# A change to a kernel

A Trainium2 kernel in raw Bass. Each change is traced through the code before it is run; then its result is given, and at the end why.

## The inputs

The reference program's inputs, by name, type and shape:

~~~text
x: float32 [32, 256, 64]
adj: float32 [32, 256, 256]
L0_gnn_W_pre: float32 [128, 64]
L0_gnn_b_pre: float32 [64]
L0_gnn_W_post: float32 [832, 64]
L0_gnn_b_post: float32 [64]
~~~

## The kernel

This version passes the check below.

~~~python
from contextlib import ExitStack
import numpy as np
import concourse.bass as bass
from concourse import mybir
F32 = mybir.dt.float32
F32R = mybir.dt.float32r
BF16 = mybir.dt.bfloat16
ALU = mybir.AluOpType
ACT = mybir.ActivationFunctionType
AX = mybir.AxisListType
P = 128
B, N, D = 32, 256, 64
H = N // P
K = 5
S = 2 ** K
ROWS = 2 * S
TILES = P // ROWS
GH = -(-P // K)
G = H * GH
R = G // TILES
PAD = GH * K
RH = R // H
FILLS = R // 2
TFILLS = -(-R // 4)
J = 3
AVG_D_LOG = 4.86
EPS = 1e-05
EMPTY = -1e9
CH = 4
CHUNKS = B // CH
TAB = K - 1 + H
STATS = 9
PE_ORDER = "L ms H adj | L H sums | L H x | L H z0 | L T H z1 | L H pq q | L T H | L T H | L T H | L T H | L T H | L T H | L H"
ACT_ORDER = "start ms adj up1 H | uv H | H x | H | T H z | H pq | T H | T H | T H sq | T H std root | T H | T H up0 | H"
DVE_ORDER = "| take | take | take | take | take | take tab | take tab | take tab | take tab | take tab rec | take tab | take fa fb"
STORE_LAG = 6
DEG_SMALL = 4
LOOP_FIRST, UNROLL = 8, 4
LOOP_TRIPS = (B - LOOP_FIRST) // UNROLL
def constants():
    sign = np.zeros((P, RH, TILES, 2, S), np.float32)
    for g in range(GH):
        for i in range(min(K, P - K * g)):
            for s in range(S):
                sign[K * g + i, g // TILES, g % TILES, :, s] = 1.0 if s >> i & 1 else -1.0
    bias = np.array([[1.0 - bin(s % S).count("1")] for s in range(P)], np.float32)
    return np.eye(P, dtype=np.float32), sign.reshape(P, -1), bias
def pna_layer(nc, x, adj, w_pre, b_pre, w_post, b_post, ident_in, sign_in, bias_in, out):
    with ExitStack() as ctx:
        def sb(name, shape, dt=F32):
            return ctx.enter_context(nc.sbuf_tensor(name, shape, dt))
        def sem(name):
            return ctx.enter_context(nc.semaphore(name))
        ident = sb("ident", [P, P])
        ident_r = sb("ident_r", [P, P], F32R)
        sign_f = sb("sign_f", [P, RH, P])
        sign = sb("sign", [P, RH, P], BF16)
        hot_bias = sb("hot_bias", [P, 1])
        w_pq = sb("w_pq", [D + 1, 2 * D])
        w_qq = sb("w_qq", [D, 2 * D])
        w_pT = sb("w_pT", [D, D + 1])
        w_fold = sb("w_fold", [D, 2, J, D])
        w_sum = sb("w_sum", [D, J, D])
        w_x = sb("w_x", [D + 1, J, D])
        w_x0 = sb("w_x0", [D + 1, D])
        w_ms = sb("w_ms", [P, J, D])
        w_mx = sb("w_mx", [P, J, D])
        w_mean = sb("w_mean", [P, 3, J])
        adj_all = sb("adj_all", [P, 2, CH, H, N])
        deg = sb("deg", [P, B * H])
        deg1 = sb("deg1", [P, B * H])
        deg_safe = sb("deg_safe", [P, B * H])
        deg_inv = sb("deg_inv", [P, B * H])
        deg_part = sb("deg_part", [P, B * H])
        scaler = sb("scaler", [P, B * H, 2])
        x_in = [sb(f"x_in{i}", [P, H, D]) for i in range(2)]
        adj_in = [sb(f"adj_in{i}", [P, H, N]) for i in range(2)]
        adjT = [sb(f"adjT{i}", [P, H, N]) for i in range(2)]
        mask = [sb(f"mask{i}", [P, H, N], BF16) for i in range(2)]
        xT = [sb(f"xT{i}", [D + 1, H, PAD]) for i in range(4)]
        pq = [sb(f"pq{i}", [P, H, 3, D]) for i in range(2)]
        table = [sb(f"table{i}", [P, G, S]) for i in range(2)]
        parts = [sb(f"parts{i}", [P, G, 2, S], F32R) for i in range(2)]
        tableT = [sb(f"tableT{i}", [P, R, P], F32R) for i in range(2)]
        hot = [sb(f"hot{i}", [P, R, N], F32R) for i in range(2)]
        acc = [sb(f"acc{i}", [P, 2, 2, N]) for i in range(2)]
        folded = sb("folded", [P, 2, N])
        best = [sb(f"best{i}", [P, N]) for i in range(2)]
        uv = [sb(f"uv{i}", [P, H, 2, D]) for i in range(2)]
        pool_a = sb("pool_a", [P, H, D])
        pool_b = sb("pool_b", [P, H, D])
        pool_c = sb("pool_c", [P, H, D])
        var = [sb(f"var{i}", [P, H, D]) for i in range(2)]
        ms = [sb(f"ms{i}", [P, H, 2, D]) for i in range(2)]
        msT = [sb(f"msT{i}", [P, H, P]) for i in range(4)]
        z = [sb(f"z{i}", [P, H, J, D]) for i in range(2)]
        zs = sb("zs", [P, H, 2, D])
        y1 = sb("y1", [P, H, D])
        y = [sb(f"y_out{i}", [P, H, D]) for i in range(2)]
        y_sq = sb("y_sq", [P, H, D])
        sumsq = sb("sumsq", [P, 2, H])
        root = sb("root", [P, 2, H])
        rstd = sb("rstd", [P, 2, H])
        result = [sb(f"result{i}", [P, H, D]) for i in range(2)]
        eps_col = sb("eps_col", [P, 1])
        ps_main = [ctx.enter_context(nc.psum_tensor(f"ps_main{i}", [P, 2, 2, N], F32)) for i in range(2)]
        ps_hot = [ctx.enter_context(nc.psum_tensor(f"ps_hot{i}", [P, 2, N], F32)) for i in range(2)]
        ps_fold = (ps_hot[0][0:D, 0, 0:D + 1], ps_hot[1][0:D + 1, 0, 0:J * D])
        ps_a = ctx.enter_context(nc.psum_tensor("ps_a", [P, 4 * P], F32))
        ps_b = ctx.enter_context(nc.psum_tensor("ps_b", [P, 4 * P], F32))
        s_const = sem("early_constants_loaded")
        s_const_late = sem("late_constants_loaded")
        s_x = [sem(f"x_loaded{i}") for i in range(2)]
        s_adj = [sem(f"adj_loaded{i}") for i in range(2)]
        s_all = [sem(f"adj_chunk_loaded{i}") for i in range(2)]
        s_out = [sem(f"stored{i}") for i in range(2)]
        s_fill = sem("fills_done")
        s_setup = sem("setup_step")
        s_setup_pe = sem("setup_pe")
        s_signs = sem("signs_ready")
        s_deg = sem("deg_step")
        s_log = sem("log_ready")
        s_adjT_ps = sem("adjT_in_psum")
        s_xT_ps = sem("xT_in_psum")
        s_q_ps = sem("q_in_psum")
        s_pq_ps = sem("pq_in_psum")
        s_tabT_ps = sem("tableT_in_psum")
        s_hot_ps = sem("hot_in_psum")
        s_sum_ps = sem("sums_in_psum")
        s_msT_ps = sem("msT_in_psum")
        s_z_ps = sem("z_in_psum")
        s_round = sem("round_in_psum")
        s_adjT = sem("adjT_ready")
        s_xT = sem("xT_ready")
        s_p = sem("p_ready")
        s_pq = sem("pq_ready")
        s_tabT = sem("tableT_ready")
        s_hot = sem("hot_ready")
        s_uv = sem("uv_ready")
        s_std = sem("std_ready")
        s_msT = sem("msT_ready")
        s_acc0 = sem("acc_started")
        s_z = sem("z_copied")
        s_sq = sem("sumsq_ready")
        s_root = sem("root_ready")
        s_tab = sem("table_step")
        s_upper = sem("upper_parts_ready")
        s_acc = sem("acc_step")
        s_fold = sem("fold_step")
        s_rstd = sem("rstd_ready")
        s_go_x = sem("go_x_transposes")
        s_go_mask = sem("go_mask")
        s_go_var = sem("go_var")
        s_mask = sem("mask_ready")
        s_lower = sem("lower_parts_ready")
        s_stat = sem("stats_step")
        s_y = sem("y_step")
        s_res = sem("result_ready")
        def wait(eng, s, value):
            if not isinstance(value, int) or value > 0:
                eng.wait_ge(s, value)
        def half(b, c):
            return 8 * b + (16 - 8 * (c % 2))
        def hot_fills(f):
            return range(sum(HOT_SLOTS[:f]), sum(HOT_SLOTS[:f + 1]))
        pe_slots = [x.split() for x in PE_ORDER.split("|")]
        act_slots = [x.split() for x in ACT_ORDER.split("|")]
        dve_slots = [x.split() for x in DVE_ORDER.split("|")]
        flat = [x for sl in pe_slots for x in sl]
        def fills_before(name):
            return flat[:flat.index(name)].count("T")
        def t_after(f, name):
            where = [i for i, x in enumerate(flat) if x == "T"][f]
            return flat.index(name) < where
        STAGE = {"q": 0, "sums": 1, "ms": 2 if any("ms" in sl for sl in pe_slots[:6]) else 1, "z0": 3}
        SEM = {"q": (s_tab, TAB), "sums": (s_uv, 1), "ms": (s_msT, 1), "z0": (s_z, 1)}
        def free_b(b, name):
            for other in STAGE:
                if other != name or 1:
                    v = b + STAGE[name] - STAGE[other] + (1 if flat.index(other) < flat.index(name) else 0)
                    if isinstance(v, int):
                        v = min(v, B)
                    sm, k = SEM[other]
                    wait(nc.tensor, sm, k * v)
        def at(s, n):
            return isinstance(s, int) and s == n
        def steps(eng, one_step):
            def has(s):
                return "".join(n for i, n in enumerate("PQMZ") if 0 <= s - i < B)
            for s in range(LOOP_FIRST):
                one_step(s, s % 4, has(s))
            with eng.Fori(0, LOOP_TRIPS) as i:
                for u in range(UNROLL):
                    one_step(UNROLL * i + (LOOP_FIRST + u), u, "PQMZ")
            for s in range(B, B + 3):
                one_step(s, s % 4, has(s))
        x_rows = x.rearrange("b (p t) d -> b p t d", t=H)
        adj_rows = adj.rearrange("b (p t) m -> b p t m", t=H)
        out_rows = out.rearrange("b (p t) d -> b p t d", t=H)
        post = w_post[D:, :].rearrange("(j k d) o -> k d j o", j=J, k=4)
        EARLY, LATE = 6, 9
        FILLED = 13
        SET_UP = 21
        DEG_FIRST = 1 + DEG_SMALL
        DEG_ALL = CHUNKS + 2 * DEG_SMALL
        block = ctx.enter_context(nc.Block())
        @block.sync
        def _(sp):
            def load(b, c):
                wait(sp, s_adjT_ps, b - 1)
                sp.dma_start(adj_in[c % 2][:], adj_rows[b]).then_inc(s_adj[c % 2], 16)
                wait(sp, s_xT_ps, b - 1)
                sp.dma_start(x_in[c % 2][:], x_rows[b]).then_inc(s_x[c % 2], 16)
            early = [
                (ident[:], ident_in),
                (w_qq[:, 0:D], w_pre[D:2 * D, :]), (w_pq[0:D, 0:D], w_pre[0:D, :]),
                (w_pq[0:D, D:2 * D], w_pre[D:2 * D, :]), (w_pq[D:D + 1, 0:D], b_pre.rearrange("(a d) -> a d", a=1)),
                (hot_bias[:], bias_in),
            ]
            late = [
                (sign_f[:].rearrange("p r c -> p (r c)"), sign_in),
                (w_x0[0:D, :], w_post[0:D, :]), (w_x0[D:D + 1, :], b_post.rearrange("(a d) -> a d", a=1)),
                (w_ms[0:D, :, :], post[0]), (w_ms[D:2 * D, :, :], post[3]),
                (w_mx[0:D, :, :], post[1]), (w_mx[D:2 * D, :, :], post[2]),
                (w_fold[:, 0, :, :], post[1]), (w_fold[:, 1, :, :], post[2]),
            ]
            assert (len(early), len(late)) == (EARLY, LATE)
            def load_chunk(c):
                if c >= 2:
                    sp.wait_ge(s_deg, 1 if c == 2 else 1 + DEG_SMALL + c - 2)
                sp.dma_start(adj_all[:, c % 2], adj_rows[CH * c:CH * c + CH].rearrange("b p t m -> p b t m")) \
                    .then_inc(s_all[c % 2], 16)
            sp.dma_start(*early[0]).then_inc(s_const, 16)
            load(0, 0)
            for dst, src in early[1:]:
                sp.dma_start(dst, src).then_inc(s_const, 16)
            sp.dma_start(*late[0]).then_inc(s_const_late, 16)
            load_chunk(0)
            load(1, 1)
            for dst, src in late[1:]:
                sp.dma_start(dst, src).then_inc(s_const_late, 16)
            for c in range(1, CHUNKS):
                load_chunk(c)
                if c in (3, 5):
                    load((c + 1) // 2, (c + 1) // 2)
            def store(b, c):
                wait(sp, s_res, b + 1)
                sp.dma_start(out_rows[b], result[c % 2][:]).then_inc(s_out[c % 2], 16)
            for b in range(UNROLL, 2 * UNROLL):
                load(b, b % 4)
                if b >= STORE_LAG:
                    store(b - STORE_LAG, (b - STORE_LAG) % 4)
            with sp.Fori(0, B // UNROLL - 2) as i:
                for u in range(UNROLL):
                    load(UNROLL * i + (2 * UNROLL + u), u)
                    store(UNROLL * i + (2 * UNROLL + u - STORE_LAG), (u - STORE_LAG) % 4)
            for b in range(B - STORE_LAG, B):
                store(b, b % 4)
            for c in range(2):
                sp.wait_ge(s_out[c], 16 * B // 2)
        @block.tensor
        def _(pe):
            def fold_p():
                pe.transpose(ps_fold[0], w_pq[:, 0:D], ident[0:D + 1, 0:D + 1]).then_inc(s_setup_pe, 1)
                pe.wait_ge(s_setup, 2)
                pe.matmul(ps_fold[1], w_pT[:], w_sum[:].rearrange("d j o -> d (j o)"), start=True, stop=True) \
                    .then_inc(s_setup_pe, 1)
            def adj_transposes(b, c):
                wait(pe, s_adj[c % 2], half(b, c))
                wait(pe, s_pq, b)
                wait(pe, s_tabT, TFILLS * (b - 1) + fills_before("adj"))
                for k in range(H):
                    for t in range(H):
                        last = pe.transpose(ps_a[:, (k * H + t) * P:(k * H + t + 1) * P],
                                            adj_in[c % 2][:, t, k::H], ident[:])
                last.then_inc(s_adjT_ps, 1)
            def x_transposes(b, c):
                wait(pe, s_x[c % 2], half(b, c))
                wait(pe, s_adjT, b + 1)
                wait(pe, s_tabT, TFILLS * (b - 1) + fills_before("x"))
                pe.sem_inc(s_go_x, 1)
                for t in range(H):
                    last = pe.transpose(ps_a[0:D, t * P:(t + 1) * P], x_in[c % 2][:, t, :], ident[:])
                last.then_inc(s_xT_ps, 1)
            def q_rows(b, c):
                wait(pe, s_xT, b + 1)
                free_b(b, "q")
                pe.matmul(ps_b[:, 0:H * PAD], w_qq[:], xT[c % 4][0:D].rearrange("d t m -> d (t m)"),
                          start=True, stop=True).then_inc(s_q_ps, 1)
            def pq_nodes(b, c):
                wait(pe, s_xT, b + 1)
                wait(pe, s_tabT, TFILLS * (b - 1) + fills_before("pq"))
                for t in range(H):
                    last = pe.matmul(ps_a[:, t * P:(t + 1) * P], xT[c % 4][:, t, 0:P], w_pq[:], start=True, stop=True)
                last.then_inc(s_pq_ps, 1)
            def hot_rows(b, c, f):
                wait(pe, s_hot, FILLS * b + f - 1)
                for r in range(2 * f, 2 * f + 2):
                    last = pe.matmul(ps_hot[(c + f) % 2][:, r % 2, :], sign[:, r % RH, :], mask[c % 2][:, r // RH, :],
                                     start=True, stop=True)
                last.then_inc(s_hot_ps, 1)
            def table_transposes(b, c, f, has):
                wait(pe, s_lower, H * b + (1 if 4 * (f + 1) <= RH else H))
                if "P" in has:
                    if t_after(f, "pq"):
                        wait(pe, s_pq, b + 2)
                    elif t_after(f, "x"):
                        wait(pe, s_xT, b + 2)
                    elif t_after(f, "adj"):
                        wait(pe, s_adjT, b + 2)
                wait(pe, s_tabT, TFILLS * b + f)
                for r in range(4 * f, min(4 * f + 4, R)):
                    last = pe.transpose(ps_a[:, (r % 4) * P:(r % 4 + 1) * P].bitcast(F32R),
                                        parts[c % 2][:, TILES * r:TILES * r + TILES].rearrange("p g a s -> p (g a s)"),
                                        ident_r[:])
                last.then_inc(s_tabT_ps, 1)
            def neighbour_sums(b, c):
                wait(pe, s_adjT, b + 1)
                wait(pe, s_pq, b + 1)
                free_b(b, "sums")
                for t in range(H):
                    for k in range(H):
                        last = pe.matmul(ps_b[:, t * P:(t + 1) * P], adjT[c % 2][:, k, t * P:(t + 1) * P],
                                         pq[c % 2][:, k, 1:3, :].rearrange("p a d -> p (a d)"),
                                         start=(k == 0), stop=(k == H - 1))
                last.then_inc(s_sum_ps, 1)
            def look_up(b, c, f):
                if f == 2:
                    wait(pe, s_acc0, b + 1)
                elif f > 2:
                    wait(pe, s_acc, (FILLS - 1) * b + f - 2)
                else:
                    wait(pe, s_acc, (FILLS - 1) * (b - 1) + FILLS - 2 + f)
                wait(pe, s_hot, FILLS * b + f + 1)
                if f % 2 == 0:
                    wait(pe, s_tabT, TFILLS * b + f // 2 + 1)
                for r in range(2 * f, 2 * f + 2):
                    for j in range(TILES):
                        rows = slice(ROWS * j, ROWS * (j + 1))
                        last = pe.matmul(ps_main[(c + f) % 2][:, j, r % 2, :], tableT[c % 2][rows, r, :],
                                         hot[c % 2][rows, r, :], start=True, stop=True)
                last.then_inc(s_round, 1)
            def ms_transposes(b, c, more):
                wait(pe, s_std, b + 1)
                free_b(b, "ms")
                for t in range(H):
                    last = pe.transpose(ps_b[:, t * P:(t + 1) * P], ms[c % 2][:, t].rearrange("p a d -> p (a d)"), ident[:])
                last.then_inc(s_msT_ps, 1)
            def z_nodes(b, c, t, has):
                if t == 0:
                    free_b(b, "z0")
                    wait(pe, s_fold, 2 * (b + 1))
                zt = ps_b[:, t * J * D:(t + 1) * J * D]
                pe.matmul(zt, xT[c % 4][:, t, 0:P], w_x[:].rearrange("d j o -> d (j o)"), start=True, stop=False)
                pe.matmul(zt, msT[c % 4][:, t, :], w_ms[:].rearrange("d j o -> d (j o)"), start=False, stop=False)
                last = pe.matmul(zt, best[c % 2][:, t * P:(t + 1) * P], w_mx[:].rearrange("d j o -> d (j o)"),
                                 start=False, stop=True)
                if t == H - 1:
                    last.then_inc(s_z_ps, 1)
            def one_step(s, c, has):
                p, q, m, n = s, s - 1, s - 2, s - 3
                if at(s, 1):
                    pe.wait_ge(s_signs, 2)
                    pe.wait_ge(s_setup, 3)
                if at(s, 3):
                    pe.wait_ge(s_setup, SET_UP)
                nt = nh = 0
                for f in range(FILLS):
                    for x in pe_slots[f]:
                        if x == "L" and "M" in has:
                            look_up(m, c - 2, f)
                        if x == "T":
                            if "Q" in has:
                                table_transposes(q, c - 1, nt, has)
                            nt += 1
                        if x == "H":
                            if "Q" in has:
                                if nh == 0:
                                    wait(pe, s_mask, s)
                                hot_rows(q, c - 1, nh)
                            nh += 1
                        if x == "sums" and "Q" in has:
                            neighbour_sums(q, c - 1)
                        if x == "adj" and "P" in has:
                            adj_transposes(p, c)
                        if x in ("z0", "z1") and "Z" in has:
                            z_nodes(n, c - 3, int(x[1]), has)
                        if x == "x" and "P" in has:
                            x_transposes(p, c)
                        if x == "pq" and "P" in has:
                            pq_nodes(p, c)
                        if x == "q" and "P" in has:
                            q_rows(p, c)
                        if x == "ms" and "M" in has and f < 6:
                            ms_transposes(m, c - 2, "Q" in has)
                        if x == "ms" and "Q" in has and f > 6:
                            ms_transposes(q, c - 1, "Q" in has)
                assert (nt, nh) == (TFILLS, FILLS)
                if at(s, 0):
                    fold_p()
            pe.wait_ge(s_const, 16 * EARLY)
            pe.wait_ge(s_fill, FILLED)
            steps(pe, one_step)
        @block.scalar
        def _(act):
            def adjT_copy(b, c):
                wait(act, s_adjT_ps, b + 1)
                wait(act, s_sum_ps, b - 1)
                wait(act, s_mask, b - 1)
                nc.scalar.activation(adjT[c % 2][:].rearrange("p k n -> p (k n)"), ps_a[:], ACT.Copy).then_inc(s_adjT, 1)
            def xT_copy(b, c):
                wait(act, s_xT_ps, b + 1)
                wait(act, s_z_ps, b - 3)
                nc.scalar.activation(xT[c % 4][0:D, :, 0:P], ps_a[0:D, 0:H * P].rearrange("p (t m) -> p t m", t=H),
                                     ACT.Copy).then_inc(s_xT, 1)
            def pq_copy(b, c):
                wait(act, s_pq_ps, b + 1)
                wait(act, s_sum_ps, b - 1)
                wait(act, s_stat, STATS * (b - 1))
                src = ps_a[:, 0:H * P].rearrange("p (t a d) -> p t a d", t=H, a=2)
                nc.scalar.activation(pq[c % 2][:, :, 0:2, :], src, ACT.Copy).then_inc(s_p, 1)
                nc.scalar.activation(pq[c % 2][:, :, 2, :], src[:, :, 1, :], ACT.Square).then_inc(s_pq, 1)
            def hot_copy(b, c, f):
                wait(act, s_hot_ps, FILLS * b + f + 1)
                if f == 0:
                    wait(act, s_round, FILLS * (b - 1))
                nc.scalar.activation(hot[c % 2][:, 2 * f:2 * f + 2, :], ps_hot[(c + f) % 2][:], ACT.Relu,
                                     bias=hot_bias[:, 0:1]).then_inc(s_hot, 1)
            def tableT_copy(b, c, f):
                wait(act, s_tabT_ps, TFILLS * b + f + 1)
                n = min(4, R - 4 * f)
                nc.scalar.activation(tableT[c % 2][:, 4 * f:4 * f + n, :],
                                     ps_a[:, 0:n * P].rearrange("p (r m) -> p r m", m=P), ACT.Copy).then_inc(s_tabT, 1)
            def uv_copy(b, c):
                wait(act, s_sum_ps, b + 1)
                wait(act, s_stat, STATS * (b - 1))
                for t in range(H):
                    last = nc.scalar.activation(uv[c % 2][:, t].rearrange("p a d -> p (a d)"), ps_b[:, t * P:(t + 1) * P],
                                                ACT.Copy, scale=deg_inv[:, bass.ds(H * b + t, 1)])
                last.then_inc(s_uv, 1)
            def std_root(b, c):
                wait(act, s_stat, STATS * (b + 1))
                nc.scalar.activation(ms[c % 2][:, :, 1, :], var[c % 2][:], ACT.Sqrt, bias=eps_col[:, 0:1]) \
                    .then_inc(s_std, 1)
            def msT_copy(b, c):
                wait(act, s_msT_ps, b + 1)
                wait(act, s_z_ps, b - 3)
                nc.scalar.activation(msT[c % 4][:].rearrange("p t n -> p (t n)"), ps_b[:, 0:H * P], ACT.Copy) \
                    .then_inc(s_msT, 1)
            def upper_parts(b, c, k):
                wait(act, s_tab, TAB * b + K + k)
                wait(act, s_tabT_ps, TFILLS * (b - 1))
                g = slice(GH * k, GH * (k + 1))
                nc.scalar.activation(parts[c % 2][:, g, 0, :], table[c % 2][:, g, :], ACT.Copy) \
                    .then_inc(s_upper, 1)
            def start_acc(b, c):
                wait(act, s_round, FILLS * b + 1)
                wait(act, s_fold, 2 * (b - 1))
                nc.scalar.activation(acc[c % 2][:], ps_main[c % 2][:], ACT.Copy).then_inc(s_acc0, 1)
            def z_copy(b, c):
                wait(act, s_z_ps, b + 1)
                wait(act, s_y, 3 * (b - 1))
                nc.scalar.activation(z[c % 2][:].rearrange("p t j o -> p (t j o)"), ps_b[:, 0:H * J * D], ACT.Copy) \
                    .then_inc(s_z, 1)
            def square_sums(b, c):
                wait(act, s_y, 3 * (b + 1))
                wait(act, s_root, b - 1)
                for t in range(H):
                    nc.scalar.activation(y_sq[:, t, :], y[c % 2][:, t, :], ACT.Square, accum_out=sumsq[:, c % 2, t:t + 1]) \
                        .then_inc(s_sq, 1)
            def norm_root(b, c):
                wait(act, s_sq, H * (b + 1))
                wait(act, s_rstd, b - 1)
                nc.scalar.activation(root[:, c % 2, :], sumsq[:, c % 2, :], ACT.Sqrt, bias=eps_col[:, 0:1],
                                     scale=1.0 / D).then_inc(s_root, 1)
            def logs():
                wait(act, s_deg, DEG_ALL)
                nc.scalar.activation(scaler[:, :, 0], deg1[:], ACT.Ln).then_inc(s_log, 1)
            def one_step(s, c, has):
                p, q, m, n = s, s - 1, s - 2, s - 3
                if at(s, 1):
                    act.wait_ge(s_const_late, 16 * LATE)
                    nc.scalar.activation(ident_r[:], ident[:], ACT.Copy).then_inc(s_signs, 1)
                    nc.scalar.activation(sign[:], sign_f[:], ACT.Copy).then_inc(s_signs, 1)
                if at(s, 3):
                    logs()
                nt = nh = 0
                for f in range(FILLS):
                    for x in act_slots[f]:
                        if x == "start" and f < 6 and "M" in has:
                            start_acc(m, c - 2)
                        if x == "start" and f > 6 and "Q" in has:
                            start_acc(q, c - 1)
                        if x == "adj" and "P" in has:
                            adjT_copy(p, c)
                        if x == "up1" and f < 6 and "Q" in has:
                            upper_parts(q, c - 1, 1)
                        if x == "up1" and f > 6 and "P" in has:
                            upper_parts(p, c, 1)
                        if x == "up0" and f < 6 and "Q" in has:
                            upper_parts(q, c - 1, 0)
                        if x == "up0" and f > 6 and "P" in has:
                            upper_parts(p, c, 0)
                        if x == "uv" and "Q" in has:
                            uv_copy(q, c - 1)
                        if x == "T":
                            if "Q" in has:
                                tableT_copy(q, c - 1, nt)
                            nt += 1
                        if x == "H":
                            if "Q" in has:
                                hot_copy(q, c - 1, nh)
                            nh += 1
                        if x == "z" and "Z" in has:
                            z_copy(n, c - 3)
                        if x == "x" and "P" in has:
                            xT_copy(p, c)
                        if x == "pq" and "P" in has:
                            pq_copy(p, c)
                        if x == "std" and "Q" in has:
                            std_root(q, c - 1)
                        if x == "sq" and "Z" in has:
                            square_sums(n, c - 3)
                        if x == "root" and "Z" in has:
                            norm_root(n, c - 3)
                        if x == "ms" and "M" in has and f < 6:
                            msT_copy(m, c - 2)
                        if x == "ms" and "Q" in has and f > 6:
                            msT_copy(q, c - 1)
                assert (nt, nh) == (TFILLS, FILLS)
            act.wait_ge(s_const, 16 * EARLY)
            act.wait_ge(s_fill, FILLED)
            steps(act, one_step)
        @block.vector
        def _(dve):
            def table_step(b, c, i):
                if i == 0:
                    wait(dve, s_q_ps, b + 1)
                    wait(dve, s_lower, H * (b - 1))
                if i < K:
                    wait(dve, s_tab, TAB * b + i)
                g = slice(0, G) if i < K - 1 else slice(GH * (i - K + 1), GH * (i - K + 2))
                i = min(i, K - 1)
                node = ps_b[:, 0:H * PAD].rearrange("p (g i) -> p g i", i=K)[:, g, i:i + 1].to_broadcast([P, g.stop - g.start, 1 << i])
                nc.vector.tensor_tensor(table[c % 2][:, g, 1 << i:2 << i], table[c % 2][:, g, 0:1 << i], node, ALU.max) \
                    .then_inc(s_tab, 1)
            def take_round(b, c, r):
                wait(dve, s_round, FILLS * b + r + 1)
                if r == 1:
                    wait(dve, s_acc0, b + 1)
                else:
                    wait(dve, s_acc, (FILLS - 1) * b + r - 1)
                a = acc[c % 2][:]
                nc.vector.tensor_tensor(a, ps_main[(c + r) % 2][:], a, ALU.max).then_inc(s_acc, 1)
            def fold(b, c, part):
                a = acc[c % 2]
                if part == 0:
                    wait(dve, s_acc, (FILLS - 1) * (b + 1))
                    wait(dve, s_fold, 2 * b)
                    nc.vector.tensor_tensor(folded[:], a[:, 0], a[:, 1], ALU.max).then_inc(s_fold, 1)
                else:
                    wait(dve, s_z_ps, b - 1)
                    wait(dve, s_fold, 2 * b + 1)
                    nc.vector.tensor_tensor(best[c % 2][:], folded[:, 0, :], folded[:, 1, :], ALU.max).then_inc(s_fold, 1)
            def norm_inverse(b, c):
                wait(dve, s_root, b + 1)
                wait(dve, s_res, b - 1)
                nc.vector.reciprocal(rstd[:, c % 2, :], root[:, c % 2, :]).then_inc(s_rstd, 1)
            done = [0]
            def degree_chunk(c):
                wait(dve, s_all[c % 2], 16 * (c // 2 + 1))
                nc.vector.tensor_reduce(deg[:, H * CH * c:H * CH * (c + 1)], adj_all[:, c % 2].rearrange("p b t m -> p (b t) m"),
                                        AX.X, ALU.add).then_inc(s_deg, 1)
                done[0] += 1
            def degree_small(a, b):
                for out_, op in ((deg1, lambda: nc.vector.tensor_scalar(deg1[:, a:b], deg[:, a:b], 1.0, None, ALU.add)),
                                 (deg_safe, lambda: nc.vector.tensor_scalar(deg_safe[:, a:b], deg[:, a:b], 1.0, None, ALU.max)),
                                 (deg_inv, lambda: nc.vector.reciprocal(deg_inv[:, a:b], deg_safe[:, a:b])),
                                 (deg_part, lambda: nc.vector.tensor_tensor(deg_part[:, a:b], deg[:, a:b], deg_inv[:, a:b],
                                                                            ALU.mult))):
                    dve.wait_ge(s_deg, done[0])
                    op().then_inc(s_deg, 1)
                    done[0] += 1
            def inverse_logs():
                dve.wait_ge(s_log, 1)
                nc.vector.tensor_scalar(scaler[:, :, 1], scaler[:, :, 0], EPS, None, ALU.max).then_inc(s_log, 1)
                dve.wait_ge(s_log, 2)
                nc.vector.reciprocal(scaler[:, :, 1], scaler[:, :, 1]).then_inc(s_log, 1)
            setups = [0]
            def link(ins):
                setups[0] += 1
                ins.then_inc(s_setup, 1)
                dve.wait_ge(s_setup, setups[0])
            def setup_weights():
                dve.wait_ge(s_const_late, 16 * LATE)
                dve.wait_ge(s_setup_pe, 1)
                link(nc.vector.tensor_copy(w_pT[:], ps_fold[0]))
                link(nc.vector.tensor_tensor(w_sum[:], w_fold[:, 0], w_fold[:, 1], ALU.add))
                dve.wait_ge(s_setup_pe, 2)
                link(nc.vector.tensor_copy(w_x[:], ps_fold[1].rearrange("d (j o) -> d j o", j=J)))
            def finish_weights():
                link(nc.vector.tensor_tensor(w_x0[0:D, :], w_x0[0:D, :], ident[0:D, 0:D], ALU.add))
                link(nc.vector.tensor_tensor(w_x[:, 0, :], w_x[:, 0, :], w_x0[:], ALU.add))
                link(nc.vector.tensor_scalar(w_mx[D:2 * D], w_mx[D:2 * D], -1.0, None, ALU.mult))
                for i, w in enumerate((w_x, w_ms, w_mx)):
                    k = w.shape[0]
                    link(nc.vector.tensor_scalar(w[:, 1, :], w[:, 1, :], 1.0 / AVG_D_LOG, None, ALU.mult))
                    link(nc.vector.tensor_scalar(w[:, 2, :], w[:, 2, :], AVG_D_LOG, None, ALU.mult))
                    link(nc.vector.tensor_reduce(w_mean[0:k, i, :], w[:], AX.X, ALU.add))
                    link(nc.vector.tensor_scalar(w_mean[0:k, i, :], w_mean[0:k, i, :], 1.0 / D, None, ALU.mult))
                    link(nc.vector.tensor_tensor(w[:], w[:], w_mean[0:k, i, :].unsqueeze(2).to_broadcast([k, J, D]),
                                                 ALU.subtract))
            def one_step(s, c, has):
                p, q, m, n = s, s - 1, s - 2, s - 3
                if at(s, 0):
                    degree_chunk(0)
                    degree_small(0, H * CH)
                nt = 0
                for r in range(FILLS):
                    for x in dve_slots[r]:
                        if x == "take" and "M" in has:
                            take_round(m, c - 2, r)
                        if x == "tab":
                            if "P" in has:
                                table_step(p, c, nt)
                            nt += 1
                        if x == "rec" and "Z" in has:
                            norm_inverse(n, c - 3)
                        if x in ("fa", "fb"):
                            if r == 12 and "M" in has:
                                fold(m, c - 2, x == "fb")
                            if r < 12 and "Z" in has:
                                fold(n, c - 3, x == "fb")
                    if at(s, 2) and r in (2, 4, 6):
                        degree_chunk(4 + r // 2)
                        if r == 6:
                            degree_small(H * CH, H * B)
                    if at(s, 3) and r == 4:
                        inverse_logs()
                if at(s, 0):
                    setup_weights()
                    degree_chunk(1)
                if at(s, 1):
                    finish_weights()
                    for k in (2, 3, 4):
                        degree_chunk(k)
                assert nt == TAB
            dve.wait_ge(s_fill, FILLED)
            steps(dve, one_step)
        @block.gpsimd
        def _(pool):
            fills = [(w_pq[D:D + 1, D:2 * D], 0.0), (eps_col[:], EPS),
                     (table[0][:, :, 0:1], EMPTY), (table[1][:, :, 0:1], EMPTY)]
            for i in range(4):
                fills += [(xT[i][0:D, :, P:PAD], 0.0), (xT[i][D:D + 1], 1.0)]
            for i, (dst, value) in enumerate(fills):
                wait(pool, s_fill, i)
                nc.gpsimd.memset(dst, value).then_inc(s_fill, 1)
            pool.wait_ge(s_fill, len(fills))
            pool.wait_ge(s_const, 16 * EARLY)
            nc.gpsimd.tensor_scalar(w_qq[:, D:2 * D], w_qq[:, 0:D], -1.0, None, ALU.mult).then_inc(s_fill, 1)
            assert len(fills) + 1 == FILLED
            def neighbours(b, c):
                wait(pool, s_adjT, b + 1)
                wait(pool, s_hot_ps, FILLS * (b - 1))
                pool.sem_inc(s_go_mask, 1)
                nc.gpsimd.tensor_scalar(mask[c % 2][:], adjT[c % 2][:], 0.0, None, ALU.is_gt).then_inc(s_mask, 1)
            def statistics(b, c):
                wait(pool, s_uv, b + 1)
                wait(pool, s_msT_ps, b - 1)
                wait(pool, s_std, b - 1)
                u, v = uv[c % 2][:, :, 0, :], uv[c % 2][:, :, 1, :]
                p, mean = pq[c % 2][:, :, 0, :], ms[c % 2][:, :, 0, :]
                part = deg_part[:, bass.ds(H * b, H)].unsqueeze(2).to_broadcast([P, H, D])
                tensors = ((pool_a[:], p, part, ALU.mult), (mean, pool_a[:], u, ALU.add),
                           (pool_a[:], p, pool_a[:], ALU.subtract), (pool_b[:], mean, u, ALU.add),
                           (pool_b[:], pool_a[:], pool_b[:], ALU.mult), (pool_c[:], u, u, ALU.mult),
                           (pool_c[:], v, pool_c[:], ALU.subtract), (pool_c[:], pool_c[:], pool_b[:], ALU.add))
                for i, (dst, a, b_, op) in enumerate(tensors):
                    wait(pool, s_stat, STATS * b + i)
                    nc.gpsimd.tensor_tensor(dst, a, b_, op).then_inc(s_stat, 1)
                wait(pool, s_stat, STATS * b + len(tensors))
                pool.sem_inc(s_go_var, 1)
                nc.gpsimd.tensor_scalar(var[c % 2][:], pool_c[:], 0.0, None, ALU.max).then_inc(s_stat, 1)
            def lower_parts(b, c, k):
                wait(pool, s_upper, H * b + k + 1)
                wait(pool, s_tabT_ps, TFILLS * (b - 1))
                g = slice(GH * k, GH * (k + 1))
                nc.gpsimd.tensor_tensor(parts[c % 2][:, g, 1, :], table[c % 2][:, g, :], parts[c % 2][:, g, 0, :],
                                        ALU.subtract).then_inc(s_lower, 1)
            def scaled_sum(b, c):
                wait(pool, s_z, b + 1)
                wait(pool, s_y, 3 * b)
                scale = scaler[:, bass.ds(H * b, H), :].unsqueeze(3).to_broadcast([P, H, 2, D])
                nc.gpsimd.tensor_tensor(zs[:], z[c % 2][:, :, 1:3, :], scale, ALU.mult).then_inc(s_y, 1)
                wait(pool, s_y, 3 * b + 1)
                nc.gpsimd.tensor_tensor(y1[:], z[c % 2][:, :, 0, :], zs[:, :, 0, :], ALU.add).then_inc(s_y, 1)
                wait(pool, s_y, 3 * b + 2)
                wait(pool, s_res, b - 1)
                nc.gpsimd.tensor_tensor(y[c % 2][:], y1[:], zs[:, :, 1, :], ALU.add).then_inc(s_y, 1)
            def normalise(b, c):
                wait(pool, s_rstd, b + 1)
                wait(pool, s_out[c % 2], half(b, c) - 16)
                nc.gpsimd.tensor_tensor(result[c % 2][:], y[c % 2][:], rstd[:, c % 2, :].unsqueeze(2).to_broadcast([P, H, D]),
                                        ALU.mult).then_inc(s_res, 1)
            def one_step(s, c, has):
                if "Q" in has:
                    lower_parts(s - 1, c - 1, 1)
                    if at(s, 1):
                        pool.wait_ge(s_deg, DEG_FIRST)
                    if at(s, 5):
                        pool.wait_ge(s_deg, DEG_ALL)
                    statistics(s - 1, c - 1)
                if "P" in has:
                    neighbours(s, c)
                if "Z" in has:
                    if at(s, 3):
                        pool.wait_ge(s_log, 3)
                    scaled_sum(s - 3, c - 3)
                    normalise(s - 3, c - 3)
                if "P" in has:
                    lower_parts(s, c, 0)
            steps(pool, one_step)
_INS = ["x", "adj", "L0_gnn_W_pre", "L0_gnn_b_pre", "L0_gnn_W_post", "L0_gnn_b_post"]
def kernel(**inputs):
    import numpy as _np
    import concourse.bacc as _bacc
    from concourse import mybir as _mybir
    from concourse.bass_utils import run_bass_kernel_spmd as _run
    nc = _bacc.Bacc("TRN2", target_bir_lowering=False, num_devices=1)
    arrays, args = {}, []
    given = [(name, inputs[name]) for name in _INS] + list(zip(("ident", "sign", "bias"), constants()))
    for name, a in given:
        a = _np.ascontiguousarray(a)
        arrays[f"in_{name}_dram"] = a
        args.append(nc.dram_tensor(f"in_{name}_dram", a.shape, _mybir.dt.from_np(a.dtype), kind="ExternalInput").ap())
    args.append(nc.dram_tensor("out_0_dram", (B, N, D), F32, kind="ExternalOutput").ap())
    pna_layer(nc, *args)
    r = _run(nc, [arrays], core_ids=[0])
    return r.results[0]["out_0_dram"]
~~~

## The check

Each version is built for the chip and then run in the instruction-level simulator with its race detector on. The run must end, and the outputs must be finite and agree with the reference within bounds. A version can fail by a data race, a semaphore race, a deadlock, NaN or inf, wrong values, a read of memory that it has not written, or a refusal by the build. The simulator fills memory that was never written with NaN and refuses most reads of bytes that still belong to an earlier tile.

## Change 1, to the kernel above

~~~diff
--- before.py
+++ after.py
@@ -35,6 +35,8 @@
 DVE_ORDER = "| take | take | take | take | take | take tab | take tab | take tab | take tab | take tab rec | take tab | take fa fb"
 STORE_LAG = 6
 DEG_SMALL = 4
+DVE_CHUNKS = 3
+TREE = 8
 LOOP_FIRST, UNROLL = 8, 4
 LOOP_TRIPS = (B - LOOP_FIRST) // UNROLL
 def constants():
@@ -119,6 +121,8 @@
         s_setup_pe = sem("setup_pe")
         s_signs = sem("signs_ready")
         s_deg = sem("deg_step")
+        s_tree = sem("deg_tree_step")
+        s_sign_in = sem("sign_loaded")
         s_log = sem("log_ready")
         s_adjT_ps = sem("adjT_in_psum")
         s_xT_ps = sem("xT_in_psum")
@@ -198,11 +202,12 @@
         adj_rows = adj.rearrange("b (p t) m -> b p t m", t=H)
         out_rows = out.rearrange("b (p t) d -> b p t d", t=H)
         post = w_post[D:, :].rearrange("(j k d) o -> k d j o", j=J, k=4)
-        EARLY, LATE = 6, 9
+        EARLY, LATE = 6, 8
         FILLED = 13
         SET_UP = 21
         DEG_FIRST = 1 + DEG_SMALL
-        DEG_ALL = CHUNKS + 2 * DEG_SMALL
+        DEG_SECOND = DVE_CHUNKS + 2 * DEG_SMALL
+        DEG_ALL = DEG_SECOND + DEG_SMALL
         block = ctx.enter_context(nc.Block())
         @block.sync
         def _(sp):
@@ -218,7 +223,6 @@
                 (hot_bias[:], bias_in),
             ]
             late = [
-                (sign_f[:].rearrange("p r c -> p (r c)"), sign_in),
                 (w_x0[0:D, :], w_post[0:D, :]), (w_x0[D:D + 1, :], b_post.rearrange("(a d) -> a d", a=1)),
                 (w_ms[0:D, :, :], post[0]), (w_ms[D:2 * D, :, :], post[3]),
                 (w_mx[0:D, :, :], post[1]), (w_mx[D:2 * D, :, :], post[2]),
@@ -227,17 +231,20 @@
             assert (len(early), len(late)) == (EARLY, LATE)
             def load_chunk(c):
                 if c >= 2:
-                    sp.wait_ge(s_deg, 1 if c == 2 else 1 + DEG_SMALL + c - 2)
+                    if c - 2 < DVE_CHUNKS:
+                        sp.wait_ge(s_deg, 1 if c == 2 else 1 + DEG_SMALL + c - 2)
+                    else:
+                        sp.wait_ge(s_tree, TREE * (c - 1 - DVE_CHUNKS))
                 sp.dma_start(adj_all[:, c % 2], adj_rows[CH * c:CH * c + CH].rearrange("b p t m -> p b t m")) \
                     .then_inc(s_all[c % 2], 16)
             sp.dma_start(*early[0]).then_inc(s_const, 16)
             load(0, 0)
             for dst, src in early[1:]:
                 sp.dma_start(dst, src).then_inc(s_const, 16)
-            sp.dma_start(*late[0]).then_inc(s_const_late, 16)
+            sp.dma_start(sign_f[:].rearrange("p r c -> p (r c)"), sign_in).then_inc(s_sign_in, 16)
             load_chunk(0)
             load(1, 1)
-            for dst, src in late[1:]:
+            for dst, src in late:
                 sp.dma_start(dst, src).then_inc(s_const_late, 16)
             for c in range(1, CHUNKS):
                 load_chunk(c)
@@ -473,17 +480,22 @@
                 wait(act, s_rstd, b - 1)
                 nc.scalar.activation(root[:, c % 2, :], sumsq[:, c % 2, :], ACT.Sqrt, bias=eps_col[:, 0:1],
                                      scale=1.0 / D).then_inc(s_root, 1)
-            def logs():
-                wait(act, s_deg, DEG_ALL)
-                nc.scalar.activation(scaler[:, :, 0], deg1[:], ACT.Ln).then_inc(s_log, 1)
+            def logs(a, b, degrees):
+                wait(act, s_deg, degrees)
+                nc.scalar.activation(scaler[:, a:b, 0], deg1[:, a:b], ACT.Ln).then_inc(s_log, 1)
             def one_step(s, c, has):
                 p, q, m, n = s, s - 1, s - 2, s - 3
+                if at(s, 0):
+                    nc.scalar.activation(ident_r[:], ident[:], ACT.Copy).then_inc(s_signs, 1)
                 if at(s, 1):
-                    act.wait_ge(s_const_late, 16 * LATE)
-                    nc.scalar.activation(ident_r[:], ident[:], ACT.Copy).then_inc(s_signs, 1)
-                    nc.scalar.activation(sign[:], sign_f[:], ACT.Copy).then_inc(s_signs, 1)
+                    upper_parts(0, 0, 1)
+                    act.wait_ge(s_deg, DEG_FIRST)
+                if at(s, 5):
+                    act.wait_ge(s_deg, DEG_SECOND)
                 if at(s, 3):
-                    logs()
+                    logs(0, H * CH * DVE_CHUNKS, DEG_SECOND)
+                if at(s, 7):
+                    logs(H * CH * DVE_CHUNKS, H * B, DEG_ALL)
                 nt = nh = 0
                 for f in range(FILLS):
                     for x in act_slots[f]:
@@ -493,9 +505,9 @@
                             start_acc(q, c - 1)
                         if x == "adj" and "P" in has:
                             adjT_copy(p, c)
-                        if x == "up1" and f < 6 and "Q" in has:
+                        if x == "up1" and f < 6 and "Q" in has and not at(s, 1):
                             upper_parts(q, c - 1, 1)
-                        if x == "up1" and f > 6 and "P" in has:
+                        if x == "up1" and f > 6 and "P" in has and not at(s, 0):
                             upper_parts(p, c, 1)
                         if x == "up0" and f < 6 and "Q" in has:
                             upper_parts(q, c - 1, 0)
@@ -517,6 +529,9 @@
                             xT_copy(p, c)
                         if x == "pq" and "P" in has:
                             pq_copy(p, c)
+                            if at(s, 0):
+                                act.wait_ge(s_sign_in, 16)
+                                nc.scalar.activation(sign[:], sign_f[:], ACT.Copy).then_inc(s_signs, 1)
                         if x == "std" and "Q" in has:
                             std_root(q, c - 1)
                         if x == "sq" and "Z" in has:
@@ -581,16 +596,16 @@
                     dve.wait_ge(s_deg, done[0])
                     op().then_inc(s_deg, 1)
                     done[0] += 1
-            def inverse_logs():
-                dve.wait_ge(s_log, 1)
-                nc.vector.tensor_scalar(scaler[:, :, 1], scaler[:, :, 0], EPS, None, ALU.max).then_inc(s_log, 1)
-                dve.wait_ge(s_log, 2)
-                nc.vector.reciprocal(scaler[:, :, 1], scaler[:, :, 1]).then_inc(s_log, 1)
+            def inverse_logs(a, b, logged):
+                dve.wait_ge(s_log, logged)
+                nc.vector.tensor_scalar(scaler[:, a:b, 1], scaler[:, a:b, 0], EPS, None, ALU.max).then_inc(s_log, 1)
+                dve.wait_ge(s_log, logged + 1)
+                nc.vector.reciprocal(scaler[:, a:b, 1], scaler[:, a:b, 1]).then_inc(s_log, 1)
             setups = [0]
-            def link(ins):
+            def link(ins, behind=0):
                 setups[0] += 1
                 ins.then_inc(s_setup, 1)
-                dve.wait_ge(s_setup, setups[0])
+                dve.wait_ge(s_setup, setups[0] - behind)
             def setup_weights():
                 dve.wait_ge(s_const_late, 16 * LATE)
                 dve.wait_ge(s_setup_pe, 1)
@@ -602,19 +617,21 @@
                 link(nc.vector.tensor_tensor(w_x0[0:D, :], w_x0[0:D, :], ident[0:D, 0:D], ALU.add))
                 link(nc.vector.tensor_tensor(w_x[:, 0, :], w_x[:, 0, :], w_x0[:], ALU.add))
                 link(nc.vector.tensor_scalar(w_mx[D:2 * D], w_mx[D:2 * D], -1.0, None, ALU.mult))
-                for i, w in enumerate((w_x, w_ms, w_mx)):
-                    k = w.shape[0]
-                    link(nc.vector.tensor_scalar(w[:, 1, :], w[:, 1, :], 1.0 / AVG_D_LOG, None, ALU.mult))
-                    link(nc.vector.tensor_scalar(w[:, 2, :], w[:, 2, :], AVG_D_LOG, None, ALU.mult))
-                    link(nc.vector.tensor_reduce(w_mean[0:k, i, :], w[:], AX.X, ALU.add))
-                    link(nc.vector.tensor_scalar(w_mean[0:k, i, :], w_mean[0:k, i, :], 1.0 / D, None, ALU.mult))
+                weights = [(i, w, w.shape[0]) for i, w in enumerate((w_x, w_ms, w_mx))]
+                for i, w, k in weights:
+                    link(nc.vector.tensor_scalar(w[:, 1, :], w[:, 1, :], 1.0 / AVG_D_LOG, None, ALU.mult), 2)
+                for i, w, k in weights:
+                    link(nc.vector.tensor_scalar(w[:, 2, :], w[:, 2, :], AVG_D_LOG, None, ALU.mult), 2)
+                for i, w, k in weights:
+                    link(nc.vector.tensor_reduce(w_mean[0:k, i, :], w[:], AX.X, ALU.add), 2)
+                for i, w, k in weights:
+                    link(nc.vector.tensor_scalar(w_mean[0:k, i, :], w_mean[0:k, i, :], 1.0 / D, None, ALU.mult), 2)
+                for i, w, k in weights:
                     link(nc.vector.tensor_tensor(w[:], w[:], w_mean[0:k, i, :].unsqueeze(2).to_broadcast([k, J, D]),
-                                                 ALU.subtract))
+                                                 ALU.subtract), 2)
+                dve.wait_ge(s_setup, SET_UP)
             def one_step(s, c, has):
                 p, q, m, n = s, s - 1, s - 2, s - 3
-                if at(s, 0):
-                    degree_chunk(0)
-                    degree_small(0, H * CH)
                 nt = 0
                 for r in range(FILLS):
                     for x in dve_slots[r]:
@@ -631,19 +648,23 @@
                                 fold(m, c - 2, x == "fb")
                             if r < 12 and "Z" in has:
                                 fold(n, c - 3, x == "fb")
-                    if at(s, 2) and r in (2, 4, 6):
-                        degree_chunk(4 + r // 2)
-                        if r == 6:
-                            degree_small(H * CH, H * B)
+                    if at(s, 1) and r == 4:
+                        degree_chunk(2)
                     if at(s, 3) and r == 4:
-                        inverse_logs()
+                        inverse_logs(0, H * CH * DVE_CHUNKS, 1)
+                    if at(s, 6) and r == 12:
+                        dve.wait_ge(s_tree, TREE * (CHUNKS - DVE_CHUNKS))
+                        degree_small(H * CH * DVE_CHUNKS, H * B)
+                    if at(s, 7) and r == 4:
+                        inverse_logs(H * CH * DVE_CHUNKS, H * B, 4)
                 if at(s, 0):
+                    degree_chunk(0)
+                    degree_small(0, H * CH)
                     setup_weights()
                     degree_chunk(1)
                 if at(s, 1):
+                    degree_small(H * CH, H * CH * DVE_CHUNKS)
                     finish_weights()
-                    for k in (2, 3, 4):
-                        degree_chunk(k)
                 assert nt == TAB
             dve.wait_ge(s_fill, FILLED)
             steps(dve, one_step)
@@ -703,20 +724,37 @@
                 wait(pool, s_out[c % 2], half(b, c) - 16)
                 nc.gpsimd.tensor_tensor(result[c % 2][:], y[c % 2][:], rstd[:, c % 2, :].unsqueeze(2).to_broadcast([P, H, D]),
                                         ALU.mult).then_inc(s_res, 1)
+            def degree_tree(c):
+                pool.wait_ge(s_all[c % 2], 16 * (c // 2 + 1))
+                rows = adj_all[:, c % 2].rearrange("p b t m -> p (b t) m")
+                for i in range(TREE):
+                    wait(pool, s_tree, TREE * (c - DVE_CHUNKS) + i)
+                    k = N >> i + 1
+                    to = rows[:, :, 0:k] if k > 1 else deg[:, H * CH * c:H * CH * (c + 1)].unsqueeze(2)
+                    nc.gpsimd.tensor_tensor(to, rows[:, :, 0:k], rows[:, :, k:2 * k], ALU.add).then_inc(s_tree, 1)
             def one_step(s, c, has):
+                if at(s, 1):
+                    neighbours(s, c)
                 if "Q" in has:
                     lower_parts(s - 1, c - 1, 1)
                     if at(s, 1):
                         pool.wait_ge(s_deg, DEG_FIRST)
                     if at(s, 5):
+                        pool.wait_ge(s_deg, DEG_SECOND)
+                    if at(s, 7):
                         pool.wait_ge(s_deg, DEG_ALL)
                     statistics(s - 1, c - 1)
-                if "P" in has:
+                if "P" in has and not at(s, 1):
                     neighbours(s, c)
                 if "Z" in has:
                     if at(s, 3):
                         pool.wait_ge(s_log, 3)
+                    if at(s, 7):
+                        pool.wait_ge(s_log, 6)
                     scaled_sum(s - 3, c - 3)
+                if isinstance(s, int) and 2 <= s < 2 + CHUNKS - DVE_CHUNKS:
+                    degree_tree(s - 2 + DVE_CHUNKS)
+                if "Z" in has:
                     normalise(s - 3, c - 3)
                 if "P" in has:
                     lower_parts(s, c, 0)
~~~

### Trace

1. The hunks in order:
 - Constants `DVE_CHUNKS = 3` and `TREE = 8`; new semaphores `s_tree` and `s_sign_in`.
 - `LATE` goes from 9 to 8; `DEG_SECOND` is new and `DEG_ALL` changes.
 - SP: `sign_f` is loaded on its own semaphore; `load_chunk` for c>=5 waits on `s_tree`.
 - ACT: `logs` is split in two; `ident_r` and `sign` are copied at step 0; `upper_parts(0, 0, 1)` moves to the head of step 1; new `s_deg` waits.
 - DVE: `inverse_logs` is split; `link` gets `behind`; `finish_weights` is regrouped; the degree chunks move, and only 0, 1 and 2 stay there.
 - Pool: `degree_tree(c)` for chunks 3 to 7 in steps 2 to 6; `neighbours(1)` comes before `lower_parts`; new waits at steps 5 and 7.

2. Late count. The list loses the sign entry and keeps eight, so `LATE` is 8. DVE still waits `16 * LATE` = 128. `sign_f` is read on ACT after `act.wait_ge(s_sign_in, 16)`, with one DMA on that semaphore. `ident` is an early constant, and ACT waits for `s_const` 96 before `steps`. `s_signs` reaches 2 before PE's step-1 wait passes.

3. `s_deg` counts. Chunk 0 gives 1 and four small steps give 5, which is DEG_FIRST. Chunk 1 gives 6, and chunk 2, in DVE step 1 at r=4, gives 7. The small steps over columns 8 to 24 give 11, and DEG_SECOND = 3 + 8 = 11. The final small steps give 15 = DEG_ALL. SP waits 1 for c=2, 1+4+1 = 6 for c=3 and 7 for c=4. Each names the reader that last used that `adj_all` half.

4. Does `link(..., 2)` leave a dependence open? After link n the wait is n-2, so instruction n+1 starts with n-2 complete. Each weight's previous operation lies three links back in groups of three, which is exactly n-2. The `w_mean` columns are separate per i. The first group follows three links with `behind=0`. The total is 3 + 3 + 15 = 21 = SET_UP, and the closing wait covers the tail. The Trainium skill (VectorE: DVE Perf Modes) warns that a same-engine read after write needs a semaphore; these waits supply it.

5. Tree arithmetic. k runs 128, 64, 32, 16, 8, 4, 2, 1. The last step writes `deg` columns from `rows[:, :, 0:1]` and `rows[:, :, 1:2]`. Every step waits `TREE * (c - 3) + i`, so the previous one is complete. The operands are SBUF fp32, legal on GpSimd. The in-place output matches its first input element for element. `deg` is read by DVE after `s_tree` 8 * 5 = 40, all five trees. The values are sound.

6. Step-1 reordering. Pool takes `neighbours(1)` first and needs `s_adjT` 2. ACT at step 1 waits `s_tab` for `upper_parts(0,0,1)`, then `s_deg` 5, then reaches `adjT_copy(1)`. DVE produces 5 at the end of step 0, before `setup_weights`. PE's `adj_transposes(1)` follows hot rows 0, which need mask 0, made in Pool step 0. `load(1, 1)` is issued with no degree wait. This part has no cycle.

7. Logs. ACT's first `logs` waits 11 and raises `s_log` to 1; DVE raises it to 3. The second waits 15 at step 7, which DVE reaches only after its step-3 increments, so it makes 4; DVE then makes 5 and 6, and Pool waits 6. The order is fixed.

8. New SP waits. SP runs one program: `for c in range(1, CHUNKS)`, with `load(2, 2)` after c=3 and `load(3, 3)` after c=5. `load(4, 0)` comes only in the next loop, `for b in range(UNROLL, 2 * UNROLL)`, after `load_chunk(7)`. The wait is `TREE * (c - 1 - DVE_CHUNKS)`: 8 for c=5, 16 for c=6, 24 for c=7. Can each value be reached with the x and adj loads already issued?

9. c=5: value 8 needs `degree_tree(3)`, since `s - 2 + DVE_CHUNKS` = 3 at s=2. Pool step 2 passes `neighbours(2)` first, which needs adjacency 2. It was issued after chunk 3. Met.
 c=6: value 16 needs `degree_tree(4)`, Pool step 3. `neighbours(3)` needs adjacency 3, issued after chunk 5. Met.

10. c=7: value 24 needs `degree_tree(5)`, Pool step 4. In that step Pool runs `lower_parts(3, ...)`, `statistics(3, ...)`, `neighbours(4, 0)`, `scaled_sum(1, ...)`, and only then the tree. `neighbours(4, 0)` starts with `wait(pool, s_adjT, b + 1)`, that is 5.
 The fifth `s_adjT` increment is ACT's `adjT_copy(4)`, which waits `s_adjT_ps` 5. That comes from PE's `adj_transposes(4, 0)`, which waits `s_adj[0]` for `half(4, 0)` = 32 + 16 = 48.
 Loads on `s_adj[0]` before `load_chunk(7)` are batches 0 and 2, total 32. The third is `load(4, 0)`, behind SP's wait for `s_tree` 24.

11. Is there any other source for either semaphore? `s_tree` is incremented only in `degree_tree`, and `s_adj` only in `load`. Before the change chunk 7 waited `s_deg` 1 + 4 + 5 = 10, met by DVE's chunk 5 at step 2, r=2, which needs nothing of batch 4. The `and not at(s, 1)` condition does not move `neighbours(4)`. The cycle stands: SP waits for Pool's tree 5, Pool for ACT's transpose copy of batch 4, ACT for PE, PE for SP's load of batch 4.

12. Weighing. The operands, counts and regrouped weight chain hold, and no unordered access was found before step 4. The cycle of step 10 depends on no timing, so it is met on every schedule once Pool enters step 4 with `s_tree` at 16. The forecast is that the run stops there.

Verdict before the run: it deadlocks (chance of passing: 3 in 100).

### Result

The version deadlocked.

~~~text
DeadlockException: Deadlock detected!
simulate(): machine quiescent with 5 timeline(s) still parked — deadlock:
  Core 0: PL waits for ACT, ACT waits for PE, PE waits for SP, SP waits for PL.
  The program has branches, so an instruction said to be still to come may never run.
  Core 0: PL is stuck at I-5776 (EventSemaphore, just before kernel.py:710): upper_parts_ready (Sem142) is 7 and must be >= 8. ACT I-3509 (Activation, kernel.py:461) would add 1, but comes 3 instructions after I-3505, where ACT is stuck; 16 more instructions would add to it.
  Core 0: ACT is stuck at I-3505 (EventSemaphore, just before kernel.py:417): adjT_in_psum (Sem118) is 4 and must be >= 5. PE I-813 (Matmult, kernel.py:281) would add 1, but comes 4 instructions after I-809, where PE is stuck; 7 more instructions would add to it.
  Core 0: PE is stuck at I-809 (EventSemaphore, just before kernel.py:281): adj_loaded0 (Sem104) is 32 and must be >= 48. SP I-94 (DMACopy, kernel.py:216) would add 16, but comes 1 instruction after I-92, where SP is stuck; 3 more instructions would add to it.
  Core 0: SP is stuck at I-92 (DMACopy, kernel.py:238): deg_tree_step (Sem115) is 16 and must be >= 24. PL I-5813 (TensorTensor, kernel.py:734) would add 1, but comes 21 instructions after I-5776, where PL is stuck; 23 more instructions would add to it.
  Core 0: DVE is stuck at I-4757 (EventSemaphore, just before kernel.py:569): round_in_psum (Sem127) is 27 and must be >= 28. PE I-819 (Matmult, kernel.py:347) would add 1, but comes 9 instructions after I-809, where PE is stuck; 128 more instructions would add to it.
~~~

## Trying a fix

Step 10 found this cycle: SP holds `s_tree` at 16 of 24 and PE holds `s_adj[0]` at 32 of 48. Pool parks slightly earlier than stated, in `lower_parts(3, ...)` with `s_upper` 7 of 8. `load(4, 4)` has to precede `load_chunk(7)`.

~~~diff
--- before.py
+++ after.py
@@ -249,10 +249,10 @@
             for c in range(1, CHUNKS):
                 load_chunk(c)
-                if c in (3, 5):
-                    load((c + 1) // 2, (c + 1) // 2)
+                if c in (3, 5, 6):
+                    load(c // 2 + 1, c // 2 + 1)
             def store(b, c):
                 wait(sp, s_res, b + 1)
                 sp.dma_start(out_rows[b], result[c % 2][:]).then_inc(s_out[c % 2], 16)
-            for b in range(UNROLL, 2 * UNROLL):
+            for b in range(UNROLL + 1, 2 * UNROLL):
                 load(b, b % 4)
                 if b >= STORE_LAG:
~~~

The early loads become batches 2, 3 and 4, and the next loop starts at 5, so each batch is loaded once. `load(4, 4)` waits only for counts of 3, reached in PE step 2, so tree 5 can finish and release chunk 7. Tree 7 in Pool step 6 then needs loads 5 and 6, which wait for nothing later. The remaining risk is a fault hidden in steps 5 to 7, where `DEG_ALL` and the second logs first run. Chance of passing: 90 in 100.

The patched version passed the check.

The check passed, so the cycle is broken and no second fault showed in steps 5 to 7; the patched version was not run on a chip. The patch cures the fault. It keeps the whole change: `load_chunk(7)` only follows a load whose counts of 3 the awaited tree already implies. By the same counts, the load could instead stand after `load(3, 3)`; that order was not run. "SP holds `s_tree`" is loose wording: SP and PE wait on those semaphores; Pool and SP raise them.

## Why change 1 failed

Each queue keeps its order, and `s_tree` and `s_adj` have no source besides `degree_tree` and `load`. A wait on SP may therefore ask only for work whose loads SP has already issued. Before the change chunk 7 waited `s_deg` 10, met in DVE step 2, which needs nothing of batch 4. No timing opens the cycle, so a chip would hang too; this version was not run on a chip.

The trace in hindsight. The forecast was right, and steps 8 to 10 decided it. Step 10 lists Pool's order in step 4 correctly, but takes the wait in `neighbours(4, 0)` as the one that holds Pool. Pool stops earlier, because ACT's `up1` stands behind `adj` in its slot. Step 11 is false where it has "Pool for ACT's transpose copy of batch 4": Pool's own wait is for the upper parts, queued behind that copy. The cycle of engines is the same. The patched version's pass agrees with what steps 4, 5 and 7 say of the link distance, the tree and the split logs, as far as the simulator sees.

To carry over. When a load's wait moves to a semaphore raised by another engine's later step, list what that step needs, in each engine's slot order, and check that whatever it needs from the queue of the waiting load stands ahead of that wait.
